# Layernorm, softmax attention and a token-shift channel-mix layer in float32

A Trainium2 kernel in raw Bass, and a series of changes to it. Each change is traced through the code, then its result is given.

The kernel runs three stages that pass intermediates through DRAM. The first normalises `x`, transposes it and projects it to q, k and v, storing q and k as three bf16 parts. The second walks 64 iterations: the tensor engine forms scores in `psum` banks 0 to 3 and the weighted values in bank 4, and it also forms the score tiles for later row maxima ahead of time in a ring of banks 5 to 7, which the vector engine reduces. The third applies the output projection, a second layernorm, the token shift and the gated feed-forward. Each engine has its own program; counted semaphores order them, either through the `Steps` helper with its starting credit or through explicit thresholds such as `s_sp` and `s_mx`.

## The inputs

The reference program's inputs, by name, type and shape:

~~~text
L0_attn_x: float32 [4, 2048, 256]
L0_attn_Wq: float32 [256, 256]
L0_attn_bq: float32 [256]
L0_attn_Wk: float32 [256, 256]
L0_attn_bk: float32 [256]
L0_attn_Wv: float32 [256, 256]
L0_attn_bv: float32 [256]
L0_attn_Wo: float32 [256, 256]
L0_attn_bo: float32 [256]
L0_ffn_W_r: float32 [256, 256]
L0_ffn_W_k: float32 [256, 256]
L0_ffn_W_v: float32 [256, 256]
L0_ffn_mu_r: float32 [256]
L0_ffn_mu_k: float32 [256]
~~~

## The kernel

This version passes the check below.

~~~python
from contextlib import ExitStack
import concourse.bass as bass
from concourse import mybir
F32 = mybir.dt.float32
BF16 = mybir.dt.bfloat16
I32 = mybir.dt.int32
ALU = mybir.AluOpType
ACT = mybir.ActivationFunctionType
AX = mybir.AxisListType
P = 128
B, N, C, H = 4, 2048, 256, 16
D = C // H
KH = C // P
TB = 512
TT = TB // P
BLOCKS = B * N // TB
BPB = N // TB
G = 4
UNITS = B * H // G
QB = N // TB
ITS = UNITS * QB
CH = N // P
KB = N // TB
PARTS = 3
PAIRS = ((0, 0), (1, 0), (2, 0), (0, 1), (1, 1), (0, 2))
SR = len(PAIRS) * D
MR = SR + PARTS
QRING = 4
SCALE = float(D) ** 0.5
EPS = 1e-5
RSQRT_SEED = float(0x5F3759DF)
DMA = 16
class Steps:
    CREDIT = 2
    def __init__(self, sem, names):
        self.sem, self.names = sem, names
    def start(self, eng):
        eng.sem_inc(self.sem, self.CREDIT * len(self.names))
    def done(self, ins):
        ins.then_inc(self.sem, 1)
    def done_alone(self, eng):
        eng.sem_inc(self.sem, 1)
    def value(self, block, name):
        return (block + self.CREDIT) * len(self.names) + self.names.index(name) + 1
    def wait(self, eng, block, name):
        eng.wait_ge(self.sem, self.value(block, name))
LN_STEPS = ([f"stats{t}" for t in range(TT)] + ["all stats"] + [f"meanvar{t}" for t in range(TT)] +
            ["eps", "shift", "seed"] + [f"newton{n}{s}" for n in range(3) for s in "abc"] +
            [f"norm{t}" for t in range(TT)])
def settle(eng, sem):
    eng.sem_inc(sem, 1)
def layernorm(dve, steps, blk, x, xn, stats, mv, w):
    ve, half, y, t, z = (w[:, n, :] for n in range(5))
    for n in range(TT):
        steps.done(dve.bn_stats(stats[:, n, :], x[:, n, :]))
    steps.wait(dve, blk, f"stats{TT - 1}")
    steps.done_alone(dve)
    for n in range(TT):
        steps.done(dve.bn_aggr(mv[:, n, :], stats[:, n, :]))
    steps.wait(dve, blk, f"meanvar{TT - 1}")
    steps.done(dve.tensor_scalar(ve, mv[:, :, 1], EPS, None, ALU.add))
    steps.wait(dve, blk, "eps")
    steps.done(dve.tensor_scalar(half.bitcast(I32), ve.bitcast(I32), 1, None, ALU.logical_shift_right))
    steps.wait(dve, blk, "shift")
    steps.done(dve.tensor_scalar(y.bitcast(I32), half.bitcast(I32), -1.0, RSQRT_SEED, ALU.mult, ALU.add))
    last = "seed"
    for n in range(3):
        steps.wait(dve, blk, last)
        steps.done(dve.tensor_tensor(t, y, y, ALU.mult))
        steps.wait(dve, blk, f"newton{n}a")
        steps.done(dve.scalar_tensor_tensor(out=z, in0=t, scalar=-0.5, in1=ve, op0=ALU.mult, op1=ALU.mult))
        steps.wait(dve, blk, f"newton{n}b")
        steps.done(dve.scalar_tensor_tensor(out=y, in0=z, scalar=1.5, in1=y, op0=ALU.add, op1=ALU.mult))
        last = f"newton{n}c"
    steps.wait(dve, blk, last)
    for n in range(TT):
        steps.done(dve.tensor_scalar(xn[:, n, :], x[:, n, :], mv[:, n, 0:1], y[:, n:n + 1],
                                     ALU.subtract, ALU.mult))
def make_identity(pool, ident, sem):
    pool.memset(ident[:, :], 0.0).then_inc(sem, 1)
    pool.wait_ge(sem, 1)
    pool.affine_select(out=ident[:, :], in_=ident[:, :], compare_op=ALU.not_equal, fill=1.0, base=0,
                       pattern=[[-1, P]], channel_multiplier=1).then_inc(sem, 1)
def stage_project(nc, psum, x, wqT, wkT, wvT, bq, bk, q_d, k_d, v_d):
    with ExitStack() as ctx:
        def sb(name, shape, dt):
            return ctx.enter_context(nc.sbuf_tensor(name, shape, dt))
        def sem(name):
            return ctx.enter_context(nc.semaphore(name))
        ident = sb("p_ident", [P, P], F32)
        w_sb = {n: sb(f"p_w{n}", [P, KH, C], F32) for n in "qkv"}
        bias = {n: sb(f"p_b{n}", [P, KH], F32) for n in "qk"}
        x_sb = [sb(f"p_x{s}", [P, TT, C], F32) for s in range(2)]
        xn = [sb(f"p_xn{s}", [P, TT, C], F32) for s in range(2)]
        xnT = [sb(f"p_xnT{s}", [P, KH, TB], F32) for s in range(2)]
        full = [sb(f"p_full{s}", [P, 4, TB], F32) for s in range(2)]
        rest = [sb(f"p_rest{s}", [P, 4, TB], F32) for s in range(2)]
        parts = [sb(f"p_parts{s}", [P, 4, PARTS, TB], BF16) for s in range(2)]
        v_sb = [sb(f"p_v{s}", [P, TT, C], F32) for s in range(2)]
        stats = sb("p_stats", [P, TT, 6], F32)
        mv = sb("p_mv", [P, TT, 2], F32)
        work = sb("p_work", [P, 5, TT], F32)
        s_w = sem("p_s_w")
        s_id = sem("p_s_id")
        s_gate = sem("p_s_gate")
        s_x = [sem(f"p_s_x{s}") for s in range(2)]
        s_wr = [sem(f"p_s_wr{s}") for s in range(2)]
        jobs = [("q", 0), ("q", 1), ("k", 0), ("k", 1)]
        ln = Steps(sem("p_s_ln"), LN_STEPS)
        pe = Steps(sem("p_s_pe"), [f"{n}{h}" for n, h in jobs] + ["v0", "v1"])
        pt = Steps(sem("p_s_pt"), ["turned0", "turned1"])
        act = Steps(sem("p_s_act"), ["xnT0", "xnT1"])
        av = Steps(sem("p_s_av"), [f"{s}{n}{h}" for n, h in jobs for s in ("full_", "part0_")] + ["v0", "v1"])
        spl = Steps(sem("p_s_spl"), [f"{s}{n}{h}" for n, h in jobs for s in ("rest_", "part1_", "part2_")])
        PER_SLOT = 4 + 4
        x_v = x.rearrange("b (m t p) c -> (b m) p t c", p=P, t=TT)
        block = ctx.enter_context(nc.Block())
        @block.sync
        def _(sp):
            for n, src in (("q", wqT), ("k", wkT), ("v", wvT)):
                sp.dma_start(w_sb[n][:, :, :], src.rearrange("(k p) n -> p k n", p=P)).then_inc(s_w, DMA)
            for n, src in (("q", bq), ("k", bk)):
                sp.dma_start(bias[n][:, :], src).then_inc(s_w, DMA)
            def load(s, blk, turn):
                sp.dma_start(x_sb[s][:, :, :], x_v[blk, :, :, :]).then_inc(s_x[s], DMA)
            def store(s, blk, turn):
                av.wait(sp, blk, "v1")
                settle(sp, s_gate)
                seq, tb = blk // BPB, blk % BPB
                for n in range(4):
                    sp.dma_start(v_d[seq * 4 + n, :, bass.ds(tb * TT, TT), :],
                                 v_sb[s][:, :, n * G * D:(n + 1) * G * D]).then_inc(s_wr[s], DMA)
                for j, (n, h) in enumerate(jobs):
                    spl.wait(sp, blk, f"part2_{n}{h}")
                    settle(sp, s_gate)
                    dst = (q_d[blk, h] if n == "q" else
                           k_d[seq, h, :, :, bass.ds(tb * TB, TB)])
                    sp.dma_start(dst.rearrange("a p t -> p a t"), parts[s][:, j, :, :]).then_inc(s_wr[s], DMA)
            for s in range(2):
                sp.sem_inc(s_wr[s], DMA)
                load(s, s, 0)
            with sp.Fori(0, BLOCKS // 2 - 1) as turn:
                for s in range(2):
                    blk = turn * 2 + s
                    ln.wait(sp, blk, f"norm{TT - 1}")
                    settle(sp, s_gate)
                    load(s, blk + 2, turn)
                    store(s, blk, turn)
            for s in range(2):
                store(s, BLOCKS - 2 + s, BLOCKS // 2 - 1)
            for s in range(2):
                sp.wait_ge(s_wr[s], DMA * (PER_SLOT * (BLOCKS // 2) + 1))
        @block.gpsimd
        def _(pool):
            make_identity(pool, ident, s_id)
        @block.vector
        def _(dve):
            ln.start(dve)
            spl.start(dve)
            def norm(blk, s, turn):
                dve.wait_ge(s_x[s], DMA * (turn + 1))
                layernorm(dve, ln, blk, x_sb[s], xn[s], stats, mv, work)
            def pair(turn, last):
                for s in range(2):
                    blk = turn * 2 + s
                    if not (last and s):
                        norm(blk + 1, 1 - s, turn + s)
                    for j, (n, h) in enumerate(jobs):
                        av.wait(dve, blk, f"part0_{n}{h}")
                        spl.done(dve.tensor_tensor(rest[s][:, j, :], full[s][:, j, :],
                                                   parts[s][:, j, 0, :], ALU.subtract))
                        spl.wait(dve, blk, f"rest_{n}{h}")
                        spl.done(dve.tensor_copy(parts[s][:, j, 1, :], rest[s][:, j, :]))
                        spl.wait(dve, blk, f"part1_{n}{h}")
                        spl.done(dve.tensor_tensor(parts[s][:, j, 2, :], rest[s][:, j, :],
                                                   parts[s][:, j, 1, :], ALU.subtract))
            norm(0, 0, 0)
            with dve.Fori(0, BLOCKS // 2 - 1) as turn:
                pair(turn, False)
            pair(BLOCKS // 2 - 1, True)
        @block.tensor
        def _(te):
            pe.start(te)
            pt.start(te)
            te.wait_ge(s_id, 2)
            te.wait_ge(s_w, DMA * 5)
            def turned(blk, s):
                ln.wait(te, blk, f"norm{TT - 1}")
                for h in range(KH):
                    for t in range(TT):
                        m = te.transpose(psum[:, h, t * P:(t + 1) * P], xn[s][:, t, h * P:(h + 1) * P],
                                         ident[:, :])
                    pt.done(m)
            def pair(turn, last):
                for s in range(2):
                    blk = turn * 2 + s
                    act.wait(te, blk, "xnT1")
                    av.wait(te, blk - 1, "v1")
                    for j, (n, h) in enumerate(jobs):
                        for k in range(KH):
                            m = te.matmul(psum[:, 2 + j, :], w_sb[n][:, k, h * P:(h + 1) * P],
                                          xnT[s][:, k, :], start=(k == 0), stop=(k == KH - 1))
                        pe.done(m)
                    if not (last and s):
                        turned(blk + 1, 1 - s)
                    for t in range(TT):
                        o = psum[:, 6 + t // 2, (t % 2) * C:(t % 2 + 1) * C]
                        for k in range(KH):
                            m = te.matmul(o, xnT[s][:, k, t * P:(t + 1) * P], w_sb["v"][:, k, :],
                                          start=(k == 0), stop=(k == KH - 1))
                        if t % 2:
                            pe.done(m)
            turned(0, 0)
            with te.Fori(0, BLOCKS // 2 - 1) as turn:
                pair(turn, False)
            pair(BLOCKS // 2 - 1, True)
        @block.scalar
        def _(ac):
            act.start(ac)
            av.start(ac)
            ac.wait_ge(s_w, DMA * 5)
            def keep_turned(blk, s):
                for h in range(KH):
                    pt.wait(ac, blk, f"turned{h}")
                    act.done(ac.copy(xnT[s][:, h, :], psum[:, h, :]))
            def pair(turn, last):
                for s in range(2):
                    blk = turn * 2 + s
                    ac.wait_ge(s_wr[s], DMA * (PER_SLOT * turn + 1))
                    for j, (n, h) in enumerate(jobs):
                        pe.wait(ac, blk, f"{n}{h}")
                        av.done(ac.activation(full[s][:, j, :], psum[:, 2 + j, :], ACT.Identity,
                                              bias=bias[n][:, h:h + 1]))
                        av.done(ac.activation(parts[s][:, j, 0, :], psum[:, 2 + j, :], ACT.Identity,
                                              bias=bias[n][:, h:h + 1]))
                    if not (last and s):
                        keep_turned(blk + 1, 1 - s)
                    for t in range(0, TT, 2):
                        pe.wait(ac, blk, f"v{t // 2}")
                        av.done(ac.copy(v_sb[s][:, t:t + 2, :].rearrange("p t c -> p (t c)"),
                                        psum[:, 6 + t // 2, :]))
            keep_turned(0, 0)
            with ac.Fori(0, BLOCKS // 2 - 1) as turn:
                pair(turn, False)
            pair(BLOCKS // 2 - 1, True)
def stage_attend(nc, psum, q_d, k_d, v_d, num_d, den_d):
    LEAD = CH + 4
    AHEAD = LEAD - CH
    ST, O, RING = 0, 4, 5
    NRING, TURN_AT = 3, CH - AHEAD + 1
    SLOTS = CH * KB + 2
    FIRST = LEAD * KB + 2
    with ExitStack() as ctx:
        def sb(name, shape, dt):
            return ctx.enter_context(nc.sbuf_tensor(name, shape, dt))
        def sem(name):
            return ctx.enter_context(nc.semaphore(name))
        ks = sb("a_ks", [MR, 2, G, N], BF16)
        qs = sb("a_qs", [MR, QRING, G * TB], BF16)
        v_in = sb("a_vin", [P, 2, CH, G * D], F32)
        v_st = sb("a_vst", [P, CH, G, 32], F32)
        p_sb = sb("a_p", [P, 2, G, TB], F32)
        o_sb = sb("a_o", [P, TB], F32)
        ident = sb("a_ident", [P, P], BF16)
        mx = sb("a_mx", [P, G * TT, KB], F32)
        m = sb("a_m", [P, G * TT], F32)
        m_rest = sb("a_mrest", [P, G * TT], F32)
        m_parts = sb("a_mparts", [P, PARTS, G * TT], BF16)
        m_rows = sb("a_mrows", [PARTS * G * TT, P], BF16)
        s_id = sem("a_s_id")
        s_one = sem("a_s_one")
        s_k = sem("a_s_k")
        s_q = sem("a_s_q")
        s_v = sem("a_s_v")
        s_vc = sem("a_s_vc")
        s_st = sem("a_s_st")
        s_exp = sem("a_s_exp")
        s_sp = sem("a_s_sp")
        s_mx = sem("a_s_mx")
        s_ch = sem("a_s_ch")
        s_mr = sem("a_s_mr")
        s_pv = sem("a_s_pv")
        s_oe = sem("a_s_oe")
        s_out = sem("a_s_out")
        s_te, s_sp_gate = sem("a_s_te"), sem("a_s_gate")
        K_INC, Q_INC, V_INC = DMA * len(PAIRS), DMA * len(PAIRS), DMA
        M_INC, OUT_INC = DMA * PARTS, DMA * 2 * G
        CHAIN = 5
        def stream(it, c):
            late = c >= CH - AHEAD
            return it + 1 + late, (c + AHEAD) % CH, c * KB + 2 * (c > TURN_AT)
        def slot(it, n):
            return FIRST + SLOTS * it + n, RING + (FIRST + n) % NRING
        TURN = (TURN_AT + 1) * KB
        SKIPPED = TURN - (CH - AHEAD) * KB
        BEFORE = range(-AHEAD, CH)
        block = ctx.enter_context(nc.Block())
        @block.sync
        def _(sp):
            def load_k(piece):
                dst = ks[:, (piece // G) % 2, piece % G, :]
                for r, (_, a) in enumerate(PAIRS):
                    sp.dma_start(dst[r * D:(r + 1) * D, :],
                                 k_d[piece // H, (piece // (H // KH)) % KH, a,
                                     bass.ds((piece % (H // KH)) * D, D), :]).then_inc(s_k, DMA)
            def load_q(it):
                seq, grp, qb = it // (G * QB), (it // QB) % G, it % QB
                src = q_d[seq * QB + qb, grp // 2, :, bass.ds((grp % 2) * G * D, G * D), :].rearrange(
                    "a (g d) t -> a d g t", d=D)
                for r, (a, _) in enumerate(PAIRS):
                    sp.dma_start(qs[r * D:(r + 1) * D, it % QRING, :].rearrange("p (g t) -> p g t", g=G),
                                 src[a]).then_inc(s_q, DMA)
            def load_v(piece):
                c = (piece % G) * (CH // G)
                sp.dma_start(v_in[:, (piece // G) % 2, bass.ds(c, CH // G), :],
                             v_d[piece // G, :, bass.ds(c, CH // G), :]).then_inc(s_v, DMA)
            def rows(it):
                sp.wait_ge(s_mx, NRING + slot(it - 1, TURN)[0] + 2)
                settle(sp, s_sp_gate)
                for a in range(PARTS):
                    sp.dma_start(qs[SR + a:SR + a + 1, it % QRING, :].rearrange("o (n p) -> o n p", p=P),
                                 m_rows[a * G * TT:(a + 1) * G * TT, :]).then_inc(s_mr, DMA)
            def out(it):
                sp.wait_ge(s_oe, it + 2)
                settle(sp, s_sp_gate)
                seq, grp, qb = it // (G * QB), (it // QB) % G, it % QB
                for g in range(G):
                    for dst, row, n, w in ((num_d, 32 * g, D, D), (den_d, 32 * g + D, 1, 1)):
                        sp.dma_start(dst[bass.ds((grp * G + g) * w, n), bass.ds(seq * N + qb * TB, TB)],
                                     o_sb[row:row + n, :]).then_inc(s_out, DMA)
            def body(it, k, q):
                sp.wait_ge(s_st, it * 2 * CH + 1)
                sp.wait_ge(s_vc, it * CH + CH)
                settle(sp, s_sp_gate)
                if k:
                    load_k(it + G)
                    load_v(it + G)
                else:
                    sp.sem_inc(s_k, K_INC)
                    sp.sem_inc(s_v, V_INC)
                if q:
                    load_q(it + QRING - 1)
                else:
                    sp.sem_inc(s_q, Q_INC)
                if not isinstance(it, int) or it + 1 < ITS:
                    rows(it + 1)
                sp.wait_ge(s_k, K_INC * (it + G + 1))
                settle(sp, s_sp_gate)
                sp.wait_ge(s_v, V_INC * (it + G + 1))
                settle(sp, s_sp_gate)
                sp.wait_ge(s_q, Q_INC * (it + QRING))
                settle(sp, s_sp_gate)
                out(it)
            sp.sem_inc(s_out, DMA)
            sp.sem_inc(s_mr, DMA)
            for n in range(G):
                load_k(n)
                if n < QRING - 1:
                    load_q(n)
                load_v(n)
                sp.wait_ge(s_k, K_INC * (n + 1))
                sp.wait_ge(s_q, Q_INC * min(n + 1, QRING - 1))
            rows(0)
            with sp.Fori(0, ITS - G) as it:
                body(it, True, True)
            for it in range(ITS - G, ITS):
                body(it, False, it + QRING - 1 < ITS)
            sp.wait_ge(s_out, DMA + OUT_INC * ITS)
        @block.gpsimd
        def _(pool):
            make_identity(pool, ident, s_id)
            pool.wait_ge(s_id, 2)
            pool.memset(v_st[:, :, :, :], 0.0).then_inc(s_one, 1)
            pool.wait_ge(s_one, 1)
            pool.memset(v_st[:, :, :, D:D + 1], 1.0).then_inc(s_one, 1)
            for u in range(2):
                pool.wait_ge(s_one, 2 + u)
                pool.memset(ks[SR:MR, u, :, :], 1.0).then_inc(s_one, 1)
            pool.wait_ge(s_one, 4)
            def copy_v(it, c):
                pool.tensor_copy(v_st[:, c, :, 0:D],
                                 v_in[:, (it // QB) % 2, c, :].rearrange("p (g d) -> p g d", g=G)
                                 ).then_inc(s_vc, 1)
            pool.wait_ge(s_v, V_INC * G)
            for c in range(CH):
                copy_v(0, c)
            with pool.Fori(0, ITS - 1) as it:
                for c in range(CH):
                    if c in (0, CH - CH // G):
                        pool.wait_ge(s_v, V_INC * (it + G + (c > 0)))
                    pool.wait_ge(s_pv, it * CH + c + 3)
                    copy_v(it + 1, c)
        @block.scalar
        def _(ac):
            ac.sem_inc(s_exp, 2)
            ac.sem_inc(s_oe, 1)
            with ac.Fori(0, ITS) as it:
                for c in range(CH):
                    ac.wait_ge(s_pv, it * CH + c + 1)
                    for half in range(2):
                        ac.wait_ge(s_st, it * 2 * CH + 2 * c + half + 1)
                        ac.activation(p_sb[:, c % 2, 2 * half:2 * half + 2, :],
                                      psum[:, ST + 2 * half:ST + 2 * half + 2, :], ACT.Exp,
                                      scale=SCALE).then_inc(s_exp, 1)
                ac.wait_ge(s_pv, it * CH + CH + 2)
                ac.wait_ge(s_out, it * OUT_INC + DMA)
                ac.copy(o_sb[:, :], psum[:, O, :]).then_inc(s_oe, 1)
        @block.vector
        def _(dve):
            def reduce(it, pair, first):
                for kb in range(KB):
                    n, bank = slot(it, first + kb)
                    dve.wait_ge(s_sp, n + 1)
                    dve.tensor_reduce(mx[:, pair, kb:kb + 1], psum[:, bank, :], AX.X, ALU.max
                                      ).then_inc(s_mx, 1)
            def chain(it, blk, first):
                dve.wait_ge(s_mx, NRING + slot(it, first + KB)[0])
                dve.tensor_reduce(m[:, :], mx[:, :, :], AX.X, ALU.max).then_inc(s_ch, 1)
                dve.wait_ge(s_ch, blk * CHAIN + 1)
                dve.tensor_scalar(m_parts[:, 0, :], m[:, :], -1.0, None, ALU.mult).then_inc(s_ch, 1)
                dve.wait_ge(s_ch, blk * CHAIN + 2)
                dve.scalar_tensor_tensor(out=m_rest[:, :], in0=m[:, :], scalar=-1.0, in1=m_parts[:, 0, :],
                                         op0=ALU.mult, op1=ALU.subtract).then_inc(s_ch, 1)
                dve.wait_ge(s_ch, blk * CHAIN + 3)
                dve.tensor_copy(m_parts[:, 1, :], m_rest[:, :]).then_inc(s_ch, 1)
                dve.wait_ge(s_ch, blk * CHAIN + 4)
                dve.tensor_tensor(m_parts[:, 2, :], m_rest[:, :], m_parts[:, 1, :], ALU.subtract
                                  ).then_inc(s_ch, 1)
            def keep_rows(it):
                n, bank = slot(it, TURN)
                dve.wait_ge(s_sp, n + 2)
                dve.wait_ge(s_mr, M_INC * (it + 1) + DMA)
                dve.tensor_copy(m_rows[:, :], psum[0:PARTS * G * TT, bank, 0:P // 2].bitcast(BF16)
                                ).then_inc(s_mx, 2)
            def body(it, steps):
                for c in steps:
                    blk, pair, first = stream(it, c)
                    reduce(it, pair, first)
                    if pair == CH - 1:
                        chain(it, blk, first)
                    if c == TURN_AT:
                        keep_rows(it)
            body(-1, BEFORE)
            with dve.Fori(0, ITS - 2) as it:
                body(it, range(CH))
            body(ITS - 2, range(CH - AHEAD))
            dve.wait_ge(s_sp, slot(ITS - 2, TURN)[0])
            dve.sem_inc(s_mx, SKIPPED)
            keep_rows(ITS - 2)
        @block.tensor
        def _(te):
            def scores(it, c, half):
                te.wait_ge(s_exp, it * 2 * CH + 2 * c + half + 1)
                for g in range(2 * half, 2 * half + 2):
                    mm = te.matmul(psum[:, ST + g, :], ks[0:MR, (it // QB) % 2, g, c * P:(c + 1) * P],
                                   qs[0:MR, it % QRING, g * TB:(g + 1) * TB], start=True, stop=True)
                mm.then_inc(s_st, 1)
            def peak(it, c, kbs):
                blk, pair, first = stream(it, c)
                for kb in kbs:
                    n, bank = slot(it, first + kb)
                    te.wait_ge(s_mx, n + 1)
                    te.matmul(psum[:, bank, :], qs[0:SR, blk % QRING, pair * P:(pair + 1) * P],
                              ks[0:SR, (blk // QB) % 2, pair // TT, kb * TB:(kb + 1) * TB],
                              start=True, stop=True).then_inc(s_sp, 1)
            def turn(it):
                n, bank = slot(it, TURN)
                te.wait_ge(s_ch, CHAIN * (it + 2))
                te.wait_ge(s_mx, n + 1)
                settle(te, s_te)
                te.transpose(psum[0:PARTS * G * TT, bank, 0:P // 2].bitcast(BF16),
                             m_parts[:, :, :].rearrange("p a n -> p (a n)"), ident[:, :]).then_inc(s_sp, 2)
            def times_v(it, c):
                te.wait_ge(s_exp, it * 2 * CH + 2 * c + 4)
                te.wait_ge(s_vc, it * CH + c + 1)
                if c == 0:
                    te.wait_ge(s_oe, it + 1)
                for g in range(G):
                    mm = te.matmul(psum[32 * g:32 * g + 32, O, :], v_st[:, c, g, :],
                                   p_sb[:, c % 2, g, :], start=(c == 0), stop=(c == CH - 1))
                mm.then_inc(s_pv, 1)
            def body(it, steps):
                te.wait_ge(s_mr, M_INC * (it + 1) + DMA)
                for c in range(CH):
                    blk, pair, _ = stream(it, c)
                    ahead = c < steps
                    if ahead and c == 0:
                        te.wait_ge(s_k, K_INC * (it + G))
                    if ahead and pair == 3 * TT:
                        te.wait_ge(s_k, K_INC * (it + G + 1))
                    if ahead and pair == 0:
                        te.wait_ge(s_q, Q_INC * (it + 3))
                    scores(it, c, 0)
                    if ahead:
                        peak(it, c, (0,))
                    scores(it, c, 1)
                    if ahead:
                        peak(it, c, (1,))
                    if c:
                        times_v(it, c - 1)
                    if ahead:
                        peak(it, c, (2, 3))
                    if c == steps and steps:
                        te.wait_ge(s_mx, NRING + slot(it, TURN)[0] - SKIPPED)
                        te.sem_inc(s_sp, SKIPPED)
                    if c == TURN_AT and steps:
                        turn(it)
                times_v(it, CH - 1)
            te.sem_inc(s_pv, 2)
            te.sem_inc(s_mx, NRING)
            te.wait_ge(s_id, 2)
            te.wait_ge(s_q, Q_INC)
            for n in range(G):
                te.wait_ge(s_k, K_INC * (n + 1))
                for pair in range(TT * n, TT * n + TT):
                    peak(-1, pair - AHEAD, range(KB))
            te.wait_ge(s_one, 4)
            te.wait_ge(s_q, Q_INC * (QRING - 1))
            for c in range(CH - AHEAD, CH):
                peak(-1, c, range(KB))
                if c == TURN_AT:
                    turn(-1)
            with te.Fori(0, ITS - 2) as it:
                body(it, CH)
            body(ITS - 2, CH - AHEAD)
            body(ITS - 1, 0)
def stage_mix(nc, psum, x, num_d, den_d, rden_d, bv, woT, bo, wrT, wkT, wvT, mu_r, mu_k, out):
    with ExitStack() as ctx:
        def sb(name, shape, dt):
            return ctx.enter_context(nc.sbuf_tensor(name, shape, dt))
        def sem(name):
            return ctx.enter_context(nc.semaphore(name))
        def two(name, shape):
            return [sb(f"m_{name}{s}", shape, F32) for s in range(2)]
        ident = sb("m_ident", [P, P], F32)
        w_sb = {n: sb(f"m_w{n}", [P, KH, C], F32) for n in "orkv"}
        col = {n: sb(f"m_{n}", [P, KH], F32) for n in ("bv", "mr", "mk")}
        bo_sb = sb("m_bo", [P, C], F32)
        x_sb, x1 = two("x", [P, TT, C]), two("x1", [P, TT, C])
        num, rden, hT = two("num", [P, KH, TB]), two("rden", [P, KH, TB]), two("hT", [P, KH, TB])
        xn = sb("m_xn", [P, TT, C], F32)
        xT = two("xT", [P, KH, TB + 1])
        diff = sb("m_diff", [P, KH, TB], F32)
        xr, xk = two("xr", [P, KH, TB]), two("xk", [P, KH, TB])
        kr, ka = sb("m_kr", [P, KH, TB], F32), sb("m_ka", [P, KH, TB], F32)
        gate = two("gate", [P, TT, C])
        y = two("y", [P, TT, C])
        W = H * B * N // P
        den, inv = sb("m_den", [P, W], F32), sb("m_inv", [P, W], F32)
        stats = sb("m_stats", [P, TT, 6], F32)
        mv = sb("m_mv", [P, TT, 2], F32)
        work = sb("m_work", [P, 5, TT], F32)
        s_w, s_id, s_gate = sem("m_s_w"), sem("m_s_id"), sem("m_s_gate")
        s_den, s_inv, s_rden = sem("m_s_den"), sem("m_s_inv"), sem("m_s_rden")
        s_in = [sem(f"m_s_in{s}") for s in range(2)]
        s_out = [sem(f"m_s_out{s}") for s in range(2)]
        HH = H // KH
        N_IN = (HH + 2) * KH
        ln = Steps(sem("m_s_ln"), ["x1"] + LN_STEPS)
        pf = Steps(sem("m_s_pf"), ["proj"])
        pf_t = Steps(sem("m_s_pt"), ["turned0", "turned1"])
        pb_ = Steps(sem("m_s_pb"), ["k", "r", "v"])
        gf = Steps(sem("m_s_gf"), ["h0", "h1", "xb"])
        gb = Steps(sem("m_s_gb"), ["sq", "y"])
        af = Steps(sem("m_s_af"), ["bias0", "bias1"])
        at = Steps(sem("m_s_at"), ["xT0", "xT1"])
        ab = Steps(sem("m_s_ab"), ["relu", "gate"])
        vb = Steps(sem("m_s_vb"), ["prev", "diff", "xk0", "xk1", "xr0", "xr1"])
        vy = Steps(sem("m_s_vy"), ["gated"])
        NW = 4 + 3 + 1
        x_v = x.rearrange("b (m t p) c -> (b m) p t c", p=P, t=TT)
        out_v = out.rearrange("b (m t p) c -> (b m) p t c", p=P, t=TT)
        block = ctx.enter_context(nc.Block())
        def turns(eng, turn):
            with eng.Fori(0, B - 1) as seq:
                for n in range(BPB):
                    turn(seq * BPB + n, n)
            for n in range(BPB):
                turn((B - 1) * BPB + n, n)
        def there(blk):
            return not isinstance(blk, int) or blk < BLOCKS
        def uses(blk):
            return blk // 2
        @block.sync
        def _(sp):
            flat = "h (a w) -> (h a) w"
            sp.dma_start(den[:, :], den_d.rearrange(flat, w=W)).then_inc(s_den, DMA)
            for n, src in (("o", woT), ("r", wrT), ("k", wkT), ("v", wvT)):
                sp.dma_start(w_sb[n][:, :, :], src.rearrange("(k p) n -> p k n", p=P)).then_inc(s_w, DMA)
            for n, src in (("bv", bv), ("mr", mu_r), ("mk", mu_k)):
                sp.dma_start(col[n][:, :], src).then_inc(s_w, DMA)
            sp.dma_start(bo_sb[:, :], bo.rearrange("(o c) -> o c", o=1).to_broadcast([P, C])
                         ).then_inc(s_w, DMA)
            def front(blk, n):
                s = n % 2
                gf.wait(sp, blk - 2, "xb")
                ln.wait(sp, blk - 2, "x1")
                settle(sp, s_gate)
                tok = bass.ds(blk * TB, TB)
                for k in range(KH):
                    sp.dma_start(num[s][:, k, :], num_d[k * P:(k + 1) * P, tok]).then_inc(s_in[s], DMA)
                    for h in range(HH):
                        sp.dma_start(rden[s][h * D:(h + 1) * D, k, :],
                                     rden_d[k * HH + h:k * HH + h + 1, tok].to_broadcast([D, TB])
                                     ).then_inc(s_in[s], DMA)
                    sp.dma_start(x_sb[s][:, 2 * k:2 * k + 2, :], x_v[blk, :, 2 * k:2 * k + 2, :]
                                 ).then_inc(s_in[s], DMA)
            def back(blk, n):
                gb.wait(sp, blk, "y")
                settle(sp, s_gate)
                sp.dma_start(out_v[blk, :, :, :], y[n % 2][:, :, :]).then_inc(s_out[n % 2], DMA)
            for s in range(2):
                sp.sem_inc(s_out[s], DMA)
            def turn(blk, n):
                if there(blk + 3):
                    front(blk + 3, n + 3)
                back(blk, n)
            sp.wait_ge(s_inv, 1)
            sp.dma_start(rden_d.rearrange(flat, w=W), inv[:, :]).then_inc(s_rden, DMA)
            sp.wait_ge(s_rden, DMA)
            for n in range(3):
                front(n, n)
            turns(sp, turn)
            for s in range(2):
                sp.wait_ge(s_out[s], DMA * (BLOCKS // 2 + 1))
        @block.gpsimd
        def _(pool):
            gf.start(pool)
            gb.start(pool)
            make_identity(pool, ident, s_id)
            pool.wait_ge(s_w, DMA * NW)
            def front(blk, n):
                s = n % 2
                pool.wait_ge(s_in[s], DMA * N_IN * (uses(blk) + 1))
                for k in range(KH):
                    pf.wait(pool, blk - 2, "proj")
                    gf.done(pool.tensor_tensor(hT[s][:, k, :], num[s][:, k, :], rden[s][:, k, :], ALU.mult))
                gf.done(pool.tensor_tensor(x_sb[s][:, :, :], x_sb[s][:, :, :],
                                           bo_sb[:, :].unsqueeze(1).to_broadcast([P, TT, C]), ALU.add))
            def turn(blk, n):
                s = n % 2
                ab.wait(pool, blk, "relu")
                pb_.wait(pool, blk - 1, "v")
                gb.done(pool.tensor_tensor(ka[:, :, :], kr[:, :, :], kr[:, :, :], ALU.mult))
                if there(blk + 2):
                    front(blk + 2, n + 2)
                vy.wait(pool, blk, "gated")
                gb.done(pool.tensor_tensor(y[s][:, :, :], y[s][:, :, :], x1[s][:, :, :], ALU.add))
            for n in range(2):
                front(n, n)
            turns(pool, turn)
        @block.scalar
        def _(ac):
            for steps in (af, at, ab):
                steps.start(ac)
            ac.wait_ge(s_w, DMA * NW)
            def add_bias(blk, n):
                for k in range(KH):
                    gf.wait(ac, blk, f"h{k}")
                    af.done(ac.activation(hT[n % 2][:, k, :], hT[n % 2][:, k, :], ACT.Identity,
                                          bias=col["bv"][:, k:k + 1]))
            def keep_turned(blk, n):
                for k in range(KH):
                    pf_t.wait(ac, blk, f"turned{k}")
                    vb.wait(ac, blk - 1, "prev")
                    at.done(ac.copy(xT[n % 2][:, k, 1:TB + 1], psum[:, 2 + k, :]))
            def turn(blk, n):
                s = n % 2
                pb_.wait(ac, blk, "k")
                gb.wait(ac, blk - 1, "sq")
                ab.done(ac.activation(kr[:, :, :], psum[:, 4:6, :], ACT.Relu))
                pb_.wait(ac, blk, "r")
                vy.wait(ac, blk - 2, "gated")
                ab.done(ac.activation(gate[s][:, :, :].rearrange("p t c -> p (t c)"),
                                      psum[:, 6:8, :].rearrange("p a c -> p (a c)"), ACT.Sigmoid))
                if there(blk + 1):
                    keep_turned(blk + 1, n + 1)
                if there(blk + 2):
                    add_bias(blk + 2, n + 2)
            add_bias(0, 0)
            keep_turned(0, 0)
            add_bias(1, 1)
            turns(ac, turn)
        @block.vector
        def _(dve):
            for steps in (ln, vb, vy):
                steps.start(dve)
            dve.wait_ge(s_den, DMA)
            dve.reciprocal(inv[:, :], den[:, :]).then_inc(s_inv, 1)
            dve.wait_ge(s_w, DMA * NW)
            def front(blk, n):
                s = n % 2
                pf.wait(dve, blk, "proj")
                gf.wait(dve, blk, "xb")
                gb.wait(dve, blk - 2, "y")
                ln.done(dve.tensor_tensor(x1[s][:, :, :].rearrange("p t c -> p (t c)"),
                                          psum[:, 0:2, :].rearrange("p a c -> p (a c)"),
                                          x_sb[s][:, :, :].rearrange("p t c -> p (t c)"), ALU.add))
                ln.wait(dve, blk, "x1")
                pf_t.wait(dve, blk - 1, "turned1")
                layernorm(dve, ln, blk, x1[s], xn, stats, mv, work)
                at.wait(dve, blk, "xT1")
                if n % BPB == 0:
                    vb.done(dve.memset(xT[s][:, :, 0:1], 0.0))
                else:
                    vb.done(dve.tensor_copy(xT[s][:, :, 0:1], xT[1 - s][:, :, TB:TB + 1]))
                vb.wait(dve, blk, "prev")
                vb.done(dve.tensor_tensor(diff[:, :, :], xT[s][:, :, 1:TB + 1], xT[s][:, :, 0:TB],
                                          ALU.subtract))
                vb.wait(dve, blk, "diff")
                pb_.wait(dve, blk - 2, "r")
                for name, dst, mu in (("xk", xk, "mk"), ("xr", xr, "mr")):
                    for k in range(KH):
                        vb.done(dve.scalar_tensor_tensor(out=dst[s][:, k, :], in0=diff[:, k, :],
                                                         scalar=col[mu][:, k:k + 1], in1=xT[s][:, k, 0:TB],
                                                         op0=ALU.mult, op1=ALU.add))
            def back(blk, n):
                s = n % 2
                pb_.wait(dve, blk, "v")
                ab.wait(dve, blk, "gate")
                dve.wait_ge(s_out[s], DMA * (uses(blk) + 1))
                vy.done(dve.tensor_tensor(y[s][:, :, :].rearrange("p t c -> p (t c)"),
                                          psum[:, 4:6, :].rearrange("p a c -> p (a c)"),
                                          gate[s][:, :, :].rearrange("p t c -> p (t c)"), ALU.mult))
            def turn(blk, n):
                if there(blk + 1):
                    front(blk + 1, n + 1)
                back(blk, n)
            front(0, 0)
            turns(dve, turn)
        @block.tensor
        def _(te):
            for steps in (pf, pf_t, pb_):
                steps.start(te)
            te.wait_ge(s_w, DMA * NW)
            te.wait_ge(s_id, 2)
            def by_token(bank, lhsT, w, steps):
                for t in range(TT):
                    for k in range(KH):
                        mm = te.matmul(psum[:, bank + t // 2, (t % 2) * C:(t % 2 + 1) * C],
                                       lhsT[:, k, t * P:(t + 1) * P], w[:, k, :],
                                       start=(k == 0), stop=(k == KH - 1))
                steps.done(mm)
            def proj(blk, n):
                af.wait(te, blk, "bias1")
                ln.wait(te, blk - 1, "x1")
                by_token(0, hT[n % 2], w_sb["o"], pf)
            def turned(blk, n):
                ln.wait(te, blk, f"norm{TT - 1}")
                at.wait(te, blk - 1, "xT1")
                for h in range(KH):
                    for t in range(TT):
                        mm = te.transpose(psum[:, 2 + h, t * P:(t + 1) * P], xn[:, t, h * P:(h + 1) * P],
                                          ident[:, :])
                    pf_t.done(mm)
            def products(blk, n):
                s = n % 2
                vb.wait(te, blk, "xk1")
                vy.wait(te, blk - 1, "gated")
                for h in range(KH):
                    for k in range(KH):
                        mm = te.matmul(psum[:, 4 + h, :], w_sb["k"][:, k, h * P:(h + 1) * P], xk[s][:, k, :],
                                       start=(k == 0), stop=(k == KH - 1))
                pb_.done(mm)
                vb.wait(te, blk, "xr1")
                ab.wait(te, blk - 1, "gate")
                by_token(6, xr[s], w_sb["r"], pb_)
            def value(blk, n):
                gb.wait(te, blk, "sq")
                by_token(4, ka, w_sb["v"], pb_)
            def turn(blk, n):
                if there(blk + 1):
                    proj(blk + 1, n + 1)
                products(blk, n)
                if there(blk + 1):
                    turned(blk + 1, n + 1)
                value(blk, n)
            proj(0, 0)
            turned(0, 0)
            turns(te, turn)
def build(nc, a):
    dram = nc.dram_tensor
    q_d = dram("q_parts", (BLOCKS, KH, PARTS, P, TB), BF16).ap()
    k_d = dram("k_parts", (B, KH, PARTS, P, N), BF16).ap()
    v_d = dram("v_rows", (UNITS, P, CH, G * D), F32).ap()
    num_d = dram("numerators", (C, B * N), F32).ap()
    den_d = dram("denominators", (H, B * N), F32).ap()
    rden_d = dram("inverse_denominators", (H, B * N), F32).ap()
    with nc.psum_tensor("psum", [P, 8, TB], F32) as psum:
        stage_project(nc, psum, a["x"], a["wqT"], a["wkT"], a["wvT"], a["bq"], a["bk"], q_d, k_d, v_d)
        stage_attend(nc, psum, q_d, k_d, v_d, num_d, den_d)
        stage_mix(nc, psum, a["x"], num_d, den_d, rden_d, a["bv"], a["woT"], a["bo"], a["fwrT"], a["fwkT"],
                  a["fwvT"], a["mu_r"], a["mu_k"], a["out"])
def kernel(L0_attn_x, L0_attn_Wq, L0_attn_bq, L0_attn_Wk, L0_attn_bk, L0_attn_Wv, L0_attn_bv,
           L0_attn_Wo, L0_attn_bo, L0_ffn_W_r, L0_ffn_W_k, L0_ffn_W_v, L0_ffn_mu_r, L0_ffn_mu_k):
    import concourse.bacc as bacc
    import numpy as np
    from concourse.bass_utils import run_bass_kernel_spmd
    turned = {"wqT": L0_attn_Wq, "wkT": L0_attn_Wk, "wvT": L0_attn_Wv, "woT": L0_attn_Wo,
              "fwrT": L0_ffn_W_r, "fwkT": L0_ffn_W_k, "fwvT": L0_ffn_W_v}
    arrays = {n: np.ascontiguousarray(np.asarray(w).T) for n, w in turned.items()}
    columns = {"bq": L0_attn_bq, "bk": L0_attn_bk, "bv": L0_attn_bv, "mu_r": L0_ffn_mu_r, "mu_k": L0_ffn_mu_k}
    arrays.update({n: np.ascontiguousarray(np.asarray(w).reshape(KH, P).T) for n, w in columns.items()})
    arrays.update(x=np.asarray(L0_attn_x), bo=np.asarray(L0_attn_bo))
    nc = bacc.Bacc("TRN2", target_bir_lowering=False, num_devices=1)
    a = {n: nc.dram_tensor(n, w.shape, mybir.dt.from_np(w.dtype), kind="ExternalInput").ap()
         for n, w in arrays.items()}
    a["out"] = nc.dram_tensor("out", (B, N, C), F32, kind="ExternalOutput").ap()
    build(nc, a)
    return run_bass_kernel_spmd(nc, [arrays], core_ids=[0]).results[0]["out"]
~~~

## The check

Each version is built for the chip and then run in the instruction-level simulator with its race detector on. The run must end, and the outputs must be finite and agree with the reference within bounds. A version can fail by a data race (a PSUM bank conflict among them), a semaphore race, a deadlock, NaN or inf, wrong values, a read of memory that it has not written, or a refusal by the build. The simulator fills memory that was never written with NaN and refuses most reads of bytes that still belong to an earlier tile.

## Change 1, to the kernel above

~~~diff
--- before.py
+++ after.py
@@ -444,7 +444,6 @@
             with dve.Fori(0, ITS - 2) as it:
                 body(it, range(CH))
             body(ITS - 2, range(CH - AHEAD))
-            dve.wait_ge(s_sp, slot(ITS - 2, TURN)[0])
             dve.sem_inc(s_mx, SKIPPED)
             keep_rows(ITS - 2)
         @block.tensor
~~~

The change removes the vector engine's wait on `s_sp` that stood before `dve.sem_inc(s_mx, SKIPPED)`, near the end of the attention stage. Two things are to be checked: whether every earlier `reduce` has finished and been counted when the extra increments reach `s_mx`, and whether the waits left in `keep_rows` still order its copy into `m_rows` after the transpose and after the previous reads of `m_rows`.

With `it` = 62, `body(ITS - 2, range(CH - AHEAD))` runs c = 0 to 11, and its last `reduce` uses slot 82 + 66·62 + 47 = 4221. `s_mx` starts at 3 from `te.sem_inc(s_mx, NRING)` and gains one per slot, so that reduce brings it to 4225. At c = 11 `stream` gives pair 15, and `chain` opens with `dve.wait_ge(s_mx, NRING + slot(it, first + KB)[0])`, which is 3 + 4222 = 4225. The vector engine passes this before `dve.sem_inc(s_mx, SKIPPED)`, so the step to 4233 follows every counted read. The tensor engine's wait for 3 + 4230 − 8 = 4225 means the same whichever update meets it, and `turn` gets its 4231 from the extra eight.

`keep_rows(62)` waits for `s_sp` at 4232. Slots 0 to 4221 give 4222, `te.sem_inc(s_sp, SKIPPED)` adds 8 and the transpose adds 2, so 4232 includes the transpose. Its `s_mr` threshold is 48·63 + 16 = 3040: the initial 16 plus every DMA of `rows(0)` to `rows(62)`, the previous readers of `m_rows`. Both orders stand without the removed line.

Verdict: it passes the check.

Result: the version passed the check.

## Change 2, to the kernel above

~~~diff
--- before.py
+++ after.py
@@ -49,9 +49,11 @@
             [f"norm{t}" for t in range(TT)])
 def settle(eng, sem):
     eng.sem_inc(sem, 1)
-def layernorm(dve, steps, blk, x, xn, stats, mv, w):
+def layernorm(dve, steps, blk, x, xn, stats, mv, w, ready=None):
     ve, half, y, t, z = (w[:, n, :] for n in range(5))
     for n in range(TT):
+        if ready:
+            steps.wait(dve, blk, ready[n])
         steps.done(dve.bn_stats(stats[:, n, :], x[:, n, :]))
     steps.wait(dve, blk, f"stats{TT - 1}")
     steps.done_alone(dve)
@@ -117,10 +119,6 @@
         block = ctx.enter_context(nc.Block())
         @block.sync
         def _(sp):
-            for n, src in (("q", wqT), ("k", wkT), ("v", wvT)):
-                sp.dma_start(w_sb[n][:, :, :], src.rearrange("(k p) n -> p k n", p=P)).then_inc(s_w, DMA)
-            for n, src in (("q", bq), ("k", bk)):
-                sp.dma_start(bias[n][:, :], src).then_inc(s_w, DMA)
             def load(s, blk, turn):
                 sp.dma_start(x_sb[s][:, :, :], x_v[blk, :, :, :]).then_inc(s_x[s], DMA)
             def store(s, blk, turn):
@@ -139,6 +137,10 @@
             for s in range(2):
                 sp.sem_inc(s_wr[s], DMA)
                 load(s, s, 0)
+            for n, src in (("q", wqT), ("k", wkT), ("v", wvT)):
+                sp.dma_start(w_sb[n][:, :, :], src.rearrange("(k p) n -> p k n", p=P)).then_inc(s_w, DMA)
+            for n, src in (("q", bq), ("k", bk)):
+                sp.dma_start(bias[n][:, :], src).then_inc(s_w, DMA)
             with sp.Fori(0, BLOCKS // 2 - 1) as turn:
                 for s in range(2):
                     blk = turn * 2 + s
~~~

The change gives `layernorm` an optional `ready` argument and moves the projection stage's weight and bias loads behind the first two loads of `x_sb` on the sync queue. Two things are to be checked: whether the waits on `s_w` still cover every first read of `w_sb` and `bias`, and whether `layernorm` issues the same instructions and waits for callers that do not pass `ready`.

`s_w` is raised by five DMAs, three into `w_sb` and two into `bias`, 16 each, for a total of 80. The Trainium skill's page "DMA: Bandwidth & Descriptors" says a transfer has landed only when its full 16 has arrived. `te.wait_ge(s_w, DMA * 5)` stands before every matmul, and `ac.wait_ge(s_w, DMA * 5)` before every activation that takes `bias`; both ask for all 80. Ahead of the moved DMAs the sync queue holds only two `sp.sem_inc(s_wr[s], DMA)` and two `load` calls. Its first wait, for `norm3`, comes later inside the `Fori`, and that norm needs `s_x[0]` at 16, not `s_w`. The waits still cover the reads, and no circle forms.

Both call sites pass eight positional arguments: one ends `x_sb[s], xn[s], stats, mv, work)`, the other `x1[s], xn, stats, mv, work)`. `ready` is the ninth parameter, so it stays `None`; `if ready:` is decided in Python while the program is built, and no extra wait is emitted. `LN_STEPS` keeps its 25 names, so every threshold of `ln` is unchanged.

Verdict: it passes the check.

Result: the version passed the check.

## Change 3, to the kernel above

~~~diff
--- before.py
+++ after.py
@@ -183,26 +183,28 @@
             pe.start(te)
             pt.start(te)
             te.wait_ge(s_id, 2)
-            te.wait_ge(s_w, DMA * 5)
             def turned(blk, s):
-                ln.wait(te, blk, f"norm{TT - 1}")
-                for h in range(KH):
-                    for t in range(TT):
+                act.wait(te, blk - 1, "xnT1")
+                for t in range(TT):
+                    ln.wait(te, blk, f"norm{t}")
+                    for h in range(KH):
                         m = te.transpose(psum[:, h, t * P:(t + 1) * P], xn[s][:, t, h * P:(h + 1) * P],
                                          ident[:, :])
-                    pt.done(m)
+                        if t == TT - 1:
+                            pt.done(m)
             def pair(turn, last):
                 for s in range(2):
                     blk = turn * 2 + s
                     act.wait(te, blk, "xnT1")
-                    av.wait(te, blk - 1, "v1")
                     for j, (n, h) in enumerate(jobs):
+                        av.wait(te, blk - 1, f"part0_{n}{h}")
                         for k in range(KH):
                             m = te.matmul(psum[:, 2 + j, :], w_sb[n][:, k, h * P:(h + 1) * P],
                                           xnT[s][:, k, :], start=(k == 0), stop=(k == KH - 1))
                         pe.done(m)
                     if not (last and s):
                         turned(blk + 1, 1 - s)
+                    av.wait(te, blk - 1, "v1")
                     for t in range(TT):
                         o = psum[:, 6 + t // 2, (t % 2) * C:(t % 2 + 1) * C]
                         for k in range(KH):
~~~

The change drops the tensor engine's wait on `s_w`, transposes token tile by token tile behind each `norm{t}`, and splits the wait on `av` per job. Two things are to be checked: whether `w_sb` is fully loaded before the first matmul that reads it, and whether each `psum` bank has been drained before the next block's transposes or matmuls write it.

On the scalar engine `keep_turned(0, 0)` comes after `ac.wait_ge(s_w, DMA * 5)`, the full 80 counts. The first matmul that reads `w_sb` stands in `pair` behind `act.wait(te, blk, "xnT1")`, for block 0 a threshold of 2·2 + 2 = 6. `act.start` supplies 4; the other two are the copies into `xnT`, made after the 80. The earlier transposes read only `xn` and `ident`. So `w_sb` is loaded in time.

Before banks 0 and 1 are rewritten, `turned` waits for `xnT1` of the previous block, so both copies are out. The Trainium skill's page "TensorE: Matmul & The Clock Gate" has matmuls finish in program order, so `turned0`, attached at t = 3, h = 0, covers all four transposes into bank 0, and `turned1` those into bank 1. `av` has ten names; `part0_` of job j has index 2j + 1, behind its `full_`, so its count covers both reads of bank 2 + j. `v1` is awaited before banks 6 and 7 are written and counts both copies. For block 0 the credit of 20 meets every threshold.

Verdict: it passes the check.

Result: the version passed the check.
